# A change to a kernel

A Trainium2 kernel in Tile for eight cores. Each change is traced through the code before it is run; then its result is given, and at the end why.

## The inputs

From the reference program:

~~~python
kernel_name = 'mk_xattn_ffn_d1_seqx_r8_cacaa6'
~~~

The reference program's inputs, by name, type and shape, before any split over the cores:

~~~text
x: bfloat16 [128, 64, 128]
ctx_1024: bfloat16 [128, 64, 128]
L0_xattn_w: bfloat16 [1, 1, 128]
L0_xattn_u: bfloat16 [1, 1, 128]
L0_ffn_Ws1: bfloat16 [128, 512]
L0_ffn_bs1: bfloat16 [512]
L0_ffn_Ws2: bfloat16 [256, 128]
L0_ffn_bs2: bfloat16 [128]
L0_ffn_We1: bfloat16 [12, 128, 768]
L0_ffn_be1: bfloat16 [12, 768]
L0_ffn_We2: bfloat16 [12, 384, 128]
L0_ffn_be2: bfloat16 [12, 128]
L0_ffn_Wr: bfloat16 [128, 12]
L0_ffn_br: bfloat16 [12]
~~~

## The kernel

This version passes the check below.

~~~python
import concourse.tile as tile
from concourse import mybir, bass
from concourse.libnrt import PhysicalAddress, logical_to_physical_core_id
from concourse.replica_groups import get_dma_mask_from_physical
dt = mybir.dt
AF = mybir.ActivationFunctionType
OP = mybir.AluOpType
AX = mybir.AxisListType
F32, BF, FH = dt.float32, dt.bfloat16, dt.float16
E, CAP, TAU = 12, 256, 1.5
def input_shard_spec():
    s = ("core_a", "core_b", "hbm")
    return {"x": (s, None, None), "ctx_1024": (s, None, None)}
def kernel(tc, ins, outs):
    nc = tc.nc
    V, A, T, G = nc.vector, nc.scalar, nc.tensor, nc.gpsimd
    out = outs[0]
    with (
        tc.tile_pool(name="sb", bufs=1) as sb,
        tc.tile_pool(name="wk", bufs=2) as wk,
        tc.tile_pool(name="pacc", bufs=1, space=bass.MemoryType.PSUM) as pacc,
        tc.tile_pool(name="ps", bufs=6, space=bass.MemoryType.PSUM) as ps,
    ):
        def bank(shape, dtype=F32):
            return ps.tile(shape, dtype, name="bk", tag="bk")
        c_sb = [sb.tile([128, 4, 128], BF, name="c_sb%d" % h) for h in range(2)]
        x_sb = [sb.tile([128, 4, 128], BF, name="x_sb%d" % h) for h in range(2)]
        tokv = lambda t: t.rearrange("b t d -> (b t) d").rearrange("(h p k) d -> h p k d", h=2, k=4)
        wu = sb.tile([128, 2], BF, name="wu")
        A.preload_act_table_set("natural_log_exp_and_others")
        nc.sync.dma_start(c_sb[0][:], tokv(ins["ctx_1024"])[0])
        nc.sync.dma_start(wu[:, 0:1], ins["L0_xattn_w"].rearrange("a b c -> c (a b)"))
        nc.sync.dma_start(wu[:, 1:2], ins["L0_xattn_u"].rearrange("a b c -> c (a b)"))
        nc.sync.dma_start(c_sb[1][:], tokv(ins["ctx_1024"])[1])
        nc.sync.dma_start(x_sb[0][:], tokv(ins["x"])[0])
        nc.sync.dma_start(x_sb[1][:], tokv(ins["x"])[1])
        wr = sb.tile([128, E], BF, name="wr")
        nc.sync.dma_start(wr[:], ins["L0_ffn_Wr"][:])
        br = sb.tile([128, E], BF, name="br")
        nc.sync.dma_start(br[:], ins["L0_ffn_br"][:].unsqueeze(0).to_broadcast([128, E]))
        ws1 = sb.tile([128, 512], BF, name="ws1")
        nc.sync.dma_start(ws1[:], ins["L0_ffn_Ws1"][:])
        ws2 = sb.tile([128, 2, 128], BF, name="ws2")
        nc.sync.dma_start(ws2[:], ins["L0_ffn_Ws2"].rearrange("(p c) d -> p c d", c=2))
        bs1 = sb.tile([128, 2, 2], BF, name="bs1")
        nc.sync.dma_start(bs1[:], ins["L0_ffn_bs1"].rearrange("(a p c) -> p a c", a=2, c=2))
        be1 = sb.tile([E, 768], BF, name="be1")
        nc.sync.dma_start(be1[:], ins["L0_ffn_be1"][:])
        brow = sb.tile([128, 13, 128], BF, name="brow")
        w1 = sb.tile([128, E, 768], BF, name="w1")
        w2 = sb.tile([128, E, 3, 128], BF, name="w2")
        for q in range(4):
            s = slice(3 * q, 3 * q + 3)
            nc.sync.dma_start(w1[:, s, :], ins["L0_ffn_We1"][s].rearrange("e d h -> d e h"))
            nc.sync.dma_start(w2[:, s], ins["L0_ffn_We2"][s].rearrange("e (p c) d -> p e c d", c=3))
        ones = sb.tile([128, 128], BF, name="ones")
        ident = sb.tile([128, 128], BF, name="ident")
        V.memset(ones[:], 1.0)
        G.affine_select(ident[:], ones[:], [[1, 128]], OP.is_equal, 0.0, base=0, channel_multiplier=-1)
        W = sb.tile([128, 9, 128], BF, name="W")
        G.tensor_copy(W[:, 3, :], ident[:])
        G.tensor_copy(W[:, 5, :], ident[:])
        V.memset(brow[:].rearrange("p a b -> p (a b)").bitcast(F32), 0.0)
        onf = sb.tile([128, 256], F32, name="onf")
        V.memset(onf[:], 1.0)
        eps = sb.tile([128, 1], F32, name="eps")
        V.memset(eps[:], 1e-5)
        idx = sb.tile([128, 208], dt.uint16, name="idx")
        V.memset(idx[:, 192:208], 0)
        nc.sync.dma_start(brow[0:1, 0:12, :], ins["L0_ffn_be2"][:].unsqueeze(0))
        nc.sync.dma_start(brow[0:1, 12, :], ins["L0_ffn_bs2"][:].unsqueeze(0))
        U = sb.tile([128, 128], BF, name="U")
        G.affine_select(U[:], ones[:], [[1, 128]], OP.is_gt, 0.0, base=0, channel_multiplier=-1)
        io12 = sb.tile([128, E], F32, name="io12")
        G.iota(io12[:], [[1, E]], base=0, channel_multiplier=0, allow_small_or_imprecise_dtypes=True)
        vals = [sb.tile([128, 2, 8], FH, name="vals%d" % h) for h in range(2)]
        for h in range(2):
            G.iota(vals[h][:, 0, :], [[0, 2], [128, 4]], base=1 + 512 * h, channel_multiplier=1, allow_small_or_imprecise_dtypes=True)
        io128 = sb.tile([128, 128, 8], FH, name="io128")
        G.iota(io128[:], [[1, 128], [0, 8]], base=0, channel_multiplier=0, allow_small_or_imprecise_dtypes=True)
        R = sb.tile([128, 8, 8, 16], FH, name="R")
        G.tensor_copy(R[:], ident[:].rearrange("p (m q) -> p m q", m=8).unsqueeze(2).to_broadcast([128, 8, 8, 16]))
        iof = sb.tile([128, 1024], FH, name="iof")
        G.iota(iof[:], [[1, 1024]], base=0, channel_multiplier=0, allow_small_or_imprecise_dtypes=True)
        PE, ACT, DVE = mybir.EngineType.PE, mybir.EngineType.Activation, mybir.EngineType.DVE
        with tc.manual_schedule(engines={PE, ACT, DVE}):
            warm = bank([128, 512])
            for _ in range(12):
                T.matmul(warm[:, 0:128], ones[:], ones[:], start=True, stop=True)
            ewp = sb.tile([128, 5], F32, name="ewp")
            dk = sb.tile([128, 256], F32, name="dk")
            acc = pacc.tile([128, 8, 128], F32, name="acc")
            S = [sb.tile([128, 4, 2, 128], BF, name="S%d" % h) for h in range(2)]
            FF = [sb.tile([128, 258], BF, name="FF%d" % h) for h in range(2)]
            GG = [sb.tile([128, 258], BF, name="GG%d" % h) for h in range(2)]
            xT = [sb.tile([128, 4, 128], BF, name="xT%d" % h) for h in range(2)]
            xTa = sb.tile([128, 8, 128], BF, name="xTa")
            t = {}
            def tl(name, h, shape, dtype=F32):
                t[name, h] = sb.tile(shape, dtype, name="%s_%d" % (name, h))
                return t[name, h]
            def turn(h):
                t["cT", h] = bank([128, 4, 128], BF)
                for b in range(4):
                    T.transpose(t["cT", h][:, b, :], c_sb[h][:, b, :], ident[:])
            def addx(h):
                T.matmul(acc[:, 4 * h:4 * h + 4, :], ident[:], x_sb[h][:], start=True, stop=False, skip_group_check=True)
            def ek(h):
                A.activation(S[h][:, :, 0, :], t["cT", h][:], AF.Exp)
            def pv(h):
                V.tensor_tensor(S[h][:, :, 1, :], t["cT", h][:], S[h][:, :, 0, :], OP.mult)
            def zs(h):
                z = t["z", h] = bank([128, 2, 256])
                for d in range(2):
                    for b in range(4):
                        T.matmul(z[:, d, :], W[:, b if d == 0 else 3 - b, :], S[h][:, b, :, :], start=(b == 0), stop=(b == 3))
            def scan(h):
                z = t["z", h]
                V.tensor_tensor_scan(FF[h][:, 1:257], dk[:], z[:, 0, :], 0.0, OP.mult, OP.add)
                V.tensor_tensor_scan(GG[h][:, 255::-1], dk[:], z[:, 1, ::-1], 0.0, OP.mult, OP.add)
                V.memset(FF[h][:, 0:256:16], 0.0)
                V.memset(GG[h][:, 16:258:16], 0.0)
            def stats(h, tag, src):
                st = tl("st" + tag, h, [128, 4, 6])
                mv = tl("mv" + tag, h, [128, 4, 2])
                for b in range(4):
                    V.bn_stats(st[:, b, :], src(b))
                for b in range(4):
                    V.bn_aggr(mv[:, b, :], st[:, b, :])
            def rstd(h, tag):
                rs = tl("rs" + tag, h, [128, 4])
                A.activation(rs[:], t["mv" + tag, h][:, :, 1], AF.Ln, bias=eps[:])
                A.activation(rs[:], rs[:], AF.Exp, scale=-0.5)
            def er(h):
                rs, mv = t["rs1", h], t["mv1", h]
                rn, mr, e = tl("rn", h, [128, 4]), tl("mr", h, [128, 4]), tl("er", h, [128, 4, 128])
                G.tensor_scalar(rn[:], rs[:], -1.0, None, OP.mult)
                G.tensor_tensor(mr[:], mv[:, :, 0], rs[:], OP.mult)
                for b in range(4):
                    A.activation(e[:, b, :], x_sb[h][:, b, :], AF.Exp, bias=mr[:, b:b + 1], scale=rn[:, b:b + 1])
            def loc(h, s):
                o = t["o%d" % s, h] = bank([128, 4, 128])
                for m in range(4):
                    T.matmul(o[:], S[h][:, m, s, :], W[:, 4 - m:8 - m, :], start=(m == 0), stop=False)
            def car(h, s):
                o = t["o%d" % s, h]
                T.matmul(o[:], FF[h][:, 128 * s:128 * s + 128], W[:, 5:9, :], start=False, stop=False)
                T.matmul(o[:], GG[h][:, 1 + 128 * s:129 + 128 * s], W[:, 0:4, :], start=False, stop=True)
            def den(h):
                d2 = tl("d2", h, [128, 4, 128])
                V.scalar_tensor_tensor(d2[:], t["er", h][:], 1.0, t["o0", h][:], OP.add, OP.mult)
            def inv(h):
                d2 = t["d2", h]
                A.activation(d2[:], d2[:], AF.Ln)
                A.activation(d2[:], d2[:], AF.Exp, scale=-1.0)
            def res(h):
                V.tensor_tensor(tl("res", h, [128, 4, 128], BF)[:], t["o1", h][:], t["d2", h][:], OP.mult)
            def add(h):
                r = t["res", h]
                xb = t["xb", h] = [bank([128, 2, 128]) for _ in range(2)]
                for i in range(2):
                    T.matmul(xb[i][:], ident[:], x_sb[h][:, 2 * i:2 * i + 2, :], start=True, stop=False)
                for i in range(2):
                    T.matmul(xb[i][:], ident[:], r[:, 2 * i:2 * i + 2, :], start=False, stop=True)
                T.matmul(acc[:, 4 * h:4 * h + 4, :], ident[:], r[:], start=False, stop=False, skip_group_check=True)
            def stats2(h):
                stats(h, "2", lambda b: t["xb", h][b // 2][:, b % 2, :])
            def apply(h):
                rs, mv, xb = t["rs2", h], t["mv2", h], t["xb", h]
                nm, xf = tl("nm", h, [128, 4]), tl("xf", h, [128, 4, 128], BF)
                V.scalar_tensor_tensor(nm[:], mv[:, :, 0], -1.0, rs[:], OP.mult, OP.mult)
                xp = t["xp", h] = bank([128, 4, 128], BF)
                for b in (0, 2, 1, 3):
                    if b >= 2:
                        A.activation(xf[:, b, :], xb[1][:, b - 2, :], AF.Identity, bias=nm[:, b:b + 1], scale=rs[:, b:b + 1])
                    else:
                        V.tensor_scalar(xf[:, b, :], xb[0][:, b, :], rs[:, b:b + 1], nm[:, b:b + 1], OP.mult, OP.add)
            def turn2(h):
                for b in (0, 2, 1, 3):
                    T.transpose(t["xp", h][:, b, :], t["xf", h][:, b, :], ident[:])
            def evac(h):
                V.tensor_copy(xT[h][:], t["xp", h][:])
                G.tensor_copy(xTa[:, 4 * h:4 * h + 4, :], xT[h][:])
            def logit(h):
                lp = t["lp", h] = bank([128, 4, E])
                for b in range(4):
                    T.matmul(lp[:, b, :], xT[h][:, b, :], wr[:], start=True, stop=True)
            def top(h):
                lg, m8, mi = tl("lg", h, [128, 4, E]), tl("m8", h, [128, 4, 8]), tl("mi", h, [128, 4, 8], dt.uint32)
                V.tensor_tensor(lg[:], t["lp", h][:], br[:].unsqueeze(1).to_broadcast([128, 4, E]), OP.add)
                for b in range(4):
                    V.max(m8[:, b, :], lg[:, b, :])
                for b in range(4):
                    V.max_index(mi[:, b, :], m8[:, b, :], lg[:, b, :])
            def onehot(h):
                ix, oh, mk = tl("ix", h, [128, 2, 4]), tl("oh", h, [128, 2, 4, E], BF), tl("mk", h, [128, 4, E], BF)
                V.tensor_copy(ix[:].rearrange("p k b -> p b k"), t["mi", h][:, :, 0:2])
                V.tensor_tensor(oh[:], io12[:].unsqueeze(1).unsqueeze(1).to_broadcast([128, 2, 4, E]), ix[:].unsqueeze(3).to_broadcast([128, 2, 4, E]), OP.is_equal)
                V.tensor_tensor(mk[:], oh[:, 0], oh[:, 1], OP.add)
            def weights(h):
                m8 = t["m8", h]
                ed, e1, wt = tl("ed", h, [128, 4]), tl("e1", h, [128, 4]), tl("wt", h, [128, 2, 4])
                G.tensor_tensor(ed[:], m8[:, :, 1], m8[:, :, 0], OP.subtract)
                A.activation(ed[:], ed[:], AF.Exp, scale=1.0 / TAU)
                A.activation(e1[:], ed[:], AF.Ln, bias=1.0)
                A.activation(wt[:, 0, :], e1[:], AF.Exp, scale=-1.0)
                G.tensor_tensor(wt[:, 1, :], wt[:, 0, :], ed[:], OP.mult)
                G.tensor_copy(vals[h][:, 1, :], wt[:].rearrange("p k b -> p (k b)"))
            def cumul(h):
                mk = t["mk", h]
                cum = t["cum", h] = bank([128, 4, E])
                if h:
                    for b in range(4):
                        T.matmul(cum[:], ones[:], t["mk", 0][:, b:b + 1, :].to_broadcast([128, 4, E]), start=(b == 0), stop=False)
                T.matmul(cum[:], U[:], mk[:], start=(h == 0), stop=False)
                for k in range(1, 4):
                    T.matmul(cum[:, k:4, :], ones[:], mk[:, 0:4 - k, :], start=False, stop=(k == 3))
            def place(h):
                tmp, qv, tt = tl("tmp", h, [128, 2, 4, E]), tl("qv", h, [128, 2, 4]), tl("tt", h, [128, 2, 4])
                lo, hi = tl("lo", h, [128, 2, 4], FH), tl("hi", h, [128, 2, 4], FH)
                V.tensor_tensor(tmp[:], t["cum", h][:].unsqueeze(1).to_broadcast([128, 2, 4, E]), t["oh", h][:], OP.mult)
                V.reduce_sum(qv[:], tmp[:], AX.X)
                V.tensor_scalar(tt[:], qv[:], 128.0, None, OP.is_ge)
                V.scalar_tensor_tensor(lo[:], tt[:], -128.0, qv[:], OP.mult, OP.add)
                V.scalar_tensor_tensor(hi[:], t["ix", h][:], 2.0, tt[:], OP.mult, OP.add)
            def spread(h):
                lo, hi = (t[n, h][:].rearrange("p k b -> p (k b)").unsqueeze(1) for n in ("lo", "hi"))
                am, eq, Bm = tl("am", h, [128, 128, 8], FH), tl("eq", h, [128, 24, 8], FH), tl("Bm", h, [128, 2, 24, 8], FH)
                V.tensor_tensor(eq[:], io128[:, 0:24, :], hi.to_broadcast([128, 24, 8]), OP.is_equal)
                V.tensor_tensor(am[:], io128[:], lo.to_broadcast([128, 128, 8]), OP.is_equal)
                V.tensor_tensor(Bm[:], eq[:].unsqueeze(1).to_broadcast([128, 2, 24, 8]), vals[h][:].unsqueeze(2).to_broadcast([128, 2, 24, 8]), OP.mult)
            def slots(h):
                for j in range(8):
                    T.matmul(tp[:], t["am", h][:, :, j], t["Bm", h][:, :, :, j], start=(h + j == 0), stop=(h + j == 8))
            turn(0)
            for j in range(4):
                A.activation(ewp[:, j:j + 1], wu[:, 0:1], AF.Exp, scale=float(j + 1))
            A.activation(ewp[:, 4:5], wu[:, 1:2], AF.Exp)
            ek(0)
            A.activation(dk[:], onf[:], AF.Copy, scale=ewp[:, 3:4])
            for blk, j in ((2, 0), (1, 1), (0, 2), (4, 4)):
                V.tensor_scalar(W[:, blk, :], ident[:], ewp[:, j:j + 1], None, OP.mult)
            pv(0)
            V.tensor_copy(W[:, 6:9, :], W[:, 2::-1, :])
            V.memset(dk[:, ::16], 0.0)
            turn(1)
            zs(0)
            addx(0)
            ek(1)
            pv(1)
            stats(0, "1", lambda b: x_sb[0][:, b, :])
            rstd(0, "1")
            loc(0, 0)
            scan(0)
            zs(1)
            er(0)
            car(0, 0)
            loc(0, 1)
            car(0, 1)
            stats(1, "1", lambda b: x_sb[1][:, b, :])
            rstd(1, "1")
            den(0)
            scan(1)
            inv(0)
            er(1)
            addx(1)
            loc(1, 0)
            car(1, 0)
            res(0)
            den(1)
            add(0)
            loc(1, 1)
            car(1, 1)
            inv(1)
            stats2(0)
            rstd(0, "2")
            res(1)
            add(1)
            apply(0)
            turn2(0)
            stats2(1)
            rstd(1, "2")
            evac(0)
            logit(0)
            top(0)
            apply(1)
            turn2(1)
            onehot(0)
            cumul(0)
            weights(0)
            place(0)
            evac(1)
            logit(1)
            spread(0)
            top(1)
            tp = bank([128, 2, 24])
            slots(0)
            onehot(1)
            cumul(1)
            weights(1)
            place(1)
            spread(1)
            slots(1)
            t16 = sb.tile([128, 24], FH, name="t16")
            V.tensor_scalar(t16[:], tp[:, 0, :], -1.0, 0.0, OP.add, OP.max)
            ip = bank([128, 192])
            for m in range(8):
                T.matmul(ip[:, m::8], R[:, m, :, :].rearrange("p a q -> p (a q)"), t16[:], start=True, stop=True)
            V.tensor_copy(idx[:, 0:192], ip[:])
        tk = sb.tile([128, 24], F32, name="tk")
        V.tensor_scalar(tk[:], tp[:, 0, :], -1.0, None, OP.add)
        tw = sb.tile([128, 24], F32, name="tw")
        V.tensor_copy(tw[:], tp[:, 1, :])
        cols = bank([128, 512])
        for i in range(6):
            o = (i // 3) * 384 + i % 3
            T.matmul(cols[:, 12 * i:12 * i + 12], be1[:, o:o + 382:3], ident[0:E, 0:E], start=True, stop=True)
        bcol = sb.tile([128, 72], F32, name="bcol")
        V.tensor_copy(bcol[:], cols[:, 0:72])
        b1 = lambda i, e: bcol[:, 12 * i + e:12 * i + e + 1]
        bsc = sb.tile([128, 2, 2], F32, name="bsc")
        V.tensor_copy(bsc[:], bs1[:])
        for h in range(2):
            acts = wk.tile([128, 2, 512], BF, name="acts")
            for c in range(2):
                pa, pg = bank([128, 512]), bank([128, 512])
                T.matmul(pg[:], ws1[:, 256 + c:512:2], xT[h][:], start=True, stop=True)
                T.matmul(pa[:], ws1[:, c:256:2], xT[h][:], start=True, stop=True)
                gl = wk.tile([128, 512], BF, name="gls")
                A.activation(gl[:], pg[:], AF.Gelu, bias=bsc[:, 1, c:c + 1])
                V.scalar_tensor_tensor(acts[:, c, :], pa[:], bsc[:, 0, c:c + 1], gl[:], OP.add, OP.mult)
            T.matmul(acc[:, 4 * h:4 * h + 4, :], ones[:], brow[:, 12:13, :].to_broadcast([128, 4, 128]), start=False, stop=False, skip_group_check=True)
            for b in range(4):
                for c in range(2):
                    T.matmul(acc[:, 4 * h + b, :], acts[:, c, 128 * b:128 * b + 128], ws2[:, c, :], start=False, stop=False, skip_group_check=True)
        xflat = xTa[:].rearrange("p b q -> p (b q)")
        def up(e):
            xg = wk.tile([128, 258], BF, name="xg", bufs=3)
            G.indirect_copy(xg[:], xflat, idx[:, 16 * e:16 * e + 17], True)
            act = wk.tile([128, 3, CAP], BF, name="act", bufs=3)
            for c in range(3):
                hp = bank([128, 2, CAP])
                T.matmul(hp[:, 1, :], w1[:, e, 384 + c:768:3], xg[:, :CAP], start=True, stop=True)
                T.matmul(hp[:, 0, :], w1[:, e, c:384:3], xg[:, :CAP], start=True, stop=True)
                gl = wk.tile([128, CAP], BF, name="gl", bufs=4)
                A.activation(gl[:], hp[:, 1, :], AF.Gelu, bias=b1(3 + c, e))
                V.scalar_tensor_tensor(act[:, c, :], hp[:, 0, :], b1(c, e), gl[:], OP.add, OP.mult)
            return act
        def down(e, act):
            yp = bank([128, 2, 128])
            yw = wk.tile([128, 2, 128], BF, name="yw", bufs=3)
            for t in range(2):
                T.matmul(yp[:, t, :], ones[:], brow[:, e, :], start=True, stop=False)
                for c in range(3):
                    T.matmul(yp[:, t, :], act[:, c, 128 * t:128 * t + 128], w2[:, e, c, :], start=False, stop=(c == 2))
            for t in range(2):
                A.activation(yw[:, t, :], yp[:, t, :], AF.Copy, scale=tw[:, 2 * e + t:2 * e + t + 1])
            return yw
        def combine(e, yw):
            for t in range(2):
                cm = wk.tile([128, 1024], BF, name="cm", bufs=4)
                V.tensor_scalar(cm[:], iof[:], tk[:, 2 * e + t:2 * e + t + 1], None, OP.is_equal)
                for b in range(8):
                    T.matmul(acc[:, b, :], cm[:, 128 * b:128 * b + 128], yw[:, t, :], start=False, stop=(e == E - 1 and t == 1), skip_group_check=True)
        acts, yws = {}, {}
        for e in range(E + 2):
            if e < E:
                acts[e] = up(e)
            if 1 <= e <= E:
                yws[e - 1] = down(e - 1, acts.pop(e - 1))
            if e >= 2:
                combine(e - 2, yws.pop(e - 2))
        o = sb.tile([128, 2, 512], BF, name="o")
        A.activation(o[:, 0, :], acc[:, 0:4, :].rearrange("p b d -> p (b d)"), AF.Copy)
        V.tensor_copy(o[:, 1, :], acc[:, 4:8, :].rearrange("p b d -> p (b d)"))
        every = [sb.tile([128, 2, 512], BF, name="every%d" % q) for q in range(7)]
        outv = out.rearrange("b t d -> (b t) d").rearrange("(r h p k) d -> r p h (k d)", r=8, h=2, p=128)
        with tc.collective(replica_groups=[list(range(8))], shared_outs=[t[:] for t in every], sems=7) as cc:
            for arm in tc.SwitchCoreId([mybir.EngineType.Pool, mybir.EngineType.SP]):
                r = arm.logical % 8
                here = arm.pa.phys
                cores = [logical_to_physical_core_id(arm.logical - r + q, arm.node_id_4) for q in range(8)]
                if r == 0:
                    cc.wait_entry_barrier(synchronizes=[t[:] for t in every])
                    nc.sync.dma_start(outv[0], o[:])
                    for q in range(1, 8):
                        inc = bin(get_dma_mask_from_physical(cores[q], here)).count("1")
                        cc.wait_inc(cc.sems[q - 1], inc, acquire=[every[q - 1][:]])
                        nc.sync.dma_start(outv[q], every[q - 1][:])
                else:
                    to = PhysicalAddress.from_phys(cores[0], node_id=arm.node_id_4)
                    cc.remote_dma(every[r - 1][:], o[:], remote_sem=cc.sems[r - 1],
                                  pid=to.pnc, routing_id=to.rid, dma_engine_mask=get_dma_mask_from_physical(here, cores[0]))
~~~

## The check

Each version is built for the chip and then run in the instruction-level simulator with its race detector on. The run must end, and the outputs must be finite and agree with the reference within bounds. A version can fail by a data race, a semaphore race, a deadlock, NaN or inf, wrong values, a read of memory that it has not written, or a refusal by the build. The simulator fills memory that was never written with NaN and refuses most reads of bytes that still belong to an earlier tile. Tile gives a tile its slot at its first write; tiles of one tag take their slots in the order in which the code first writes them, while other ready work may be reordered; a deadlock over slots is found when the kernel is built.

## Change 1, to the kernel above

~~~diff
--- before.py
+++ after.py
@@ -36,8 +36,6 @@
         nc.sync.dma_start(x_sb[1][:], tokv(ins["x"])[1])
         wr = sb.tile([128, E], BF, name="wr")
         nc.sync.dma_start(wr[:], ins["L0_ffn_Wr"][:])
-        br = sb.tile([128, E], BF, name="br")
-        nc.sync.dma_start(br[:], ins["L0_ffn_br"][:].unsqueeze(0).to_broadcast([128, E]))
         ws1 = sb.tile([128, 512], BF, name="ws1")
         nc.sync.dma_start(ws1[:], ins["L0_ffn_Ws1"][:])
         ws2 = sb.tile([128, 2, 128], BF, name="ws2")
@@ -46,7 +44,7 @@
         nc.sync.dma_start(bs1[:], ins["L0_ffn_bs1"].rearrange("(a p c) -> p a c", a=2, c=2))
         be1 = sb.tile([E, 768], BF, name="be1")
         nc.sync.dma_start(be1[:], ins["L0_ffn_be1"][:])
-        brow = sb.tile([128, 13, 128], BF, name="brow")
+        brow = sb.tile([128, 14, 128], BF, name="brow")
         w1 = sb.tile([128, E, 768], BF, name="w1")
         w2 = sb.tile([128, E, 3, 128], BF, name="w2")
         for q in range(4):
@@ -68,6 +66,7 @@
         idx = sb.tile([128, 208], dt.uint16, name="idx")
         V.memset(idx[:, 192:208], 0)
         nc.sync.dma_start(brow[0:1, 0:12, :], ins["L0_ffn_be2"][:].unsqueeze(0))
+        nc.sync.dma_start(brow[0:1, 13, 0:E], ins["L0_ffn_br"][:].unsqueeze(0))
         nc.sync.dma_start(brow[0:1, 12, :], ins["L0_ffn_bs2"][:].unsqueeze(0))
         U = sb.tile([128, 128], BF, name="U")
         G.affine_select(U[:], ones[:], [[1, 128]], OP.is_gt, 0.0, base=0, channel_multiplier=-1)
@@ -82,11 +81,11 @@
         G.tensor_copy(R[:], ident[:].rearrange("p (m q) -> p m q", m=8).unsqueeze(2).to_broadcast([128, 8, 8, 16]))
         iof = sb.tile([128, 1024], FH, name="iof")
         G.iota(iof[:], [[1, 1024]], base=0, channel_multiplier=0, allow_small_or_imprecise_dtypes=True)
+        bsc = sb.tile([128, 2, 2], F32, name="bsc")
+        G.tensor_copy(bsc[:], bs1[:])
         PE, ACT, DVE = mybir.EngineType.PE, mybir.EngineType.Activation, mybir.EngineType.DVE
         with tc.manual_schedule(engines={PE, ACT, DVE}):
             warm = bank([128, 512])
-            for _ in range(12):
-                T.matmul(warm[:, 0:128], ones[:], ones[:], start=True, stop=True)
             ewp = sb.tile([128, 5], F32, name="ewp")
             dk = sb.tile([128, 256], F32, name="dk")
             acc = pacc.tile([128, 8, 128], F32, name="acc")
@@ -157,37 +156,39 @@
                 V.tensor_tensor(tl("res", h, [128, 4, 128], BF)[:], t["o1", h][:], t["d2", h][:], OP.mult)
             def add(h):
                 r = t["res", h]
-                xb = t["xb", h] = [bank([128, 2, 128]) for _ in range(2)]
-                for i in range(2):
-                    T.matmul(xb[i][:], ident[:], x_sb[h][:, 2 * i:2 * i + 2, :], start=True, stop=False)
-                for i in range(2):
-                    T.matmul(xb[i][:], ident[:], r[:, 2 * i:2 * i + 2, :], start=False, stop=True)
+                xb = t["xb", h] = [bank([128, 1, 128]), bank([128, 3, 128])]
+                for i, bs in ((1, slice(1, 4)), (0, slice(0, 1))):
+                    T.matmul(xb[i][:], ident[:], x_sb[h][:, bs, :], start=True, stop=False)
+                for i, bs in ((1, slice(1, 4)), (0, slice(0, 1))):
+                    T.matmul(xb[i][:], ident[:], r[:, bs, :], start=False, stop=True)
                 T.matmul(acc[:, 4 * h:4 * h + 4, :], ident[:], r[:], start=False, stop=False, skip_group_check=True)
             def stats2(h):
-                stats(h, "2", lambda b: t["xb", h][b // 2][:, b % 2, :])
+                stats(h, "2", lambda b: t["xb", h][b > 0][:, max(b - 1, 0), :])
             def apply(h):
                 rs, mv, xb = t["rs2", h], t["mv2", h], t["xb", h]
                 nm, xf = tl("nm", h, [128, 4]), tl("xf", h, [128, 4, 128], BF)
                 V.scalar_tensor_tensor(nm[:], mv[:, :, 0], -1.0, rs[:], OP.mult, OP.mult)
                 xp = t["xp", h] = bank([128, 4, 128], BF)
-                for b in (0, 2, 1, 3):
-                    if b >= 2:
-                        A.activation(xf[:, b, :], xb[1][:, b - 2, :], AF.Identity, bias=nm[:, b:b + 1], scale=rs[:, b:b + 1])
+                for b in range(4):
+                    if b:
+                        A.activation(xf[:, b, :], xb[1][:, b - 1, :], AF.Identity, bias=nm[:, b:b + 1], scale=rs[:, b:b + 1])
                     else:
                         V.tensor_scalar(xf[:, b, :], xb[0][:, b, :], rs[:, b:b + 1], nm[:, b:b + 1], OP.mult, OP.add)
             def turn2(h):
-                for b in (0, 2, 1, 3):
+                for b in range(4):
                     T.transpose(t["xp", h][:, b, :], t["xf", h][:, b, :], ident[:])
             def evac(h):
                 V.tensor_copy(xT[h][:], t["xp", h][:])
                 G.tensor_copy(xTa[:, 4 * h:4 * h + 4, :], xT[h][:])
             def logit(h):
+                lp = t["lp", h]
+                for b in range(4):
+                    T.matmul(lp[:, b, :], xT[h][:, b, :], wr[:], start=False, stop=(b == 3))
+            def prelogit(h):
                 lp = t["lp", h] = bank([128, 4, E])
-                for b in range(4):
-                    T.matmul(lp[:, b, :], xT[h][:, b, :], wr[:], start=True, stop=True)
+                T.matmul(lp[:], ones[:], brow[:, 13:14, 0:E].to_broadcast([128, 4, E]), start=True, stop=False)
             def top(h):
-                lg, m8, mi = tl("lg", h, [128, 4, E]), tl("m8", h, [128, 4, 8]), tl("mi", h, [128, 4, 8], dt.uint32)
-                V.tensor_tensor(lg[:], t["lp", h][:], br[:].unsqueeze(1).to_broadcast([128, 4, E]), OP.add)
+                lg, m8, mi = t["lp", h], tl("m8", h, [128, 4, 8]), tl("mi", h, [128, 4, 8], dt.uint32)
                 for b in range(4):
                     V.max(m8[:, b, :], lg[:, b, :])
                 for b in range(4):
@@ -199,13 +200,11 @@
                 V.tensor_tensor(mk[:], oh[:, 0], oh[:, 1], OP.add)
             def weights(h):
                 m8 = t["m8", h]
-                ed, e1, wt = tl("ed", h, [128, 4]), tl("e1", h, [128, 4]), tl("wt", h, [128, 2, 4])
-                G.tensor_tensor(ed[:], m8[:, :, 1], m8[:, :, 0], OP.subtract)
-                A.activation(ed[:], ed[:], AF.Exp, scale=1.0 / TAU)
-                A.activation(e1[:], ed[:], AF.Ln, bias=1.0)
-                A.activation(wt[:, 0, :], e1[:], AF.Exp, scale=-1.0)
-                G.tensor_tensor(wt[:, 1, :], wt[:, 0, :], ed[:], OP.mult)
-                G.tensor_copy(vals[h][:, 1, :], wt[:].rearrange("p k b -> p (k b)"))
+                ed = tl("ed", h, [128, 4])
+                G.tensor_tensor(ed[:], m8[:, :, 0], m8[:, :, 1], OP.subtract)
+                A.activation(ed[:], ed[:], AF.Tanh, scale=0.5 / TAU)
+                G.tensor_scalar(vals[h][:, 1, 0:4], ed[:], 0.5, 0.5, OP.mult, OP.add)
+                G.tensor_scalar(vals[h][:, 1, 4:8], ed[:], -0.5, 0.5, OP.mult, OP.add)
             def cumul(h):
                 mk = t["mk", h]
                 cum = t["cum", h] = bank([128, 4, E])
@@ -227,11 +226,22 @@
                 lo, hi = (t[n, h][:].rearrange("p k b -> p (k b)").unsqueeze(1) for n in ("lo", "hi"))
                 am, eq, Bm = tl("am", h, [128, 128, 8], FH), tl("eq", h, [128, 24, 8], FH), tl("Bm", h, [128, 2, 24, 8], FH)
                 V.tensor_tensor(eq[:], io128[:, 0:24, :], hi.to_broadcast([128, 24, 8]), OP.is_equal)
-                V.tensor_tensor(am[:], io128[:], lo.to_broadcast([128, 128, 8]), OP.is_equal)
+                (V if h else G).tensor_tensor(am[:], io128[:], lo.to_broadcast([128, 128, 8]), OP.is_equal)
                 V.tensor_tensor(Bm[:], eq[:].unsqueeze(1).to_broadcast([128, 2, 24, 8]), vals[h][:].unsqueeze(2).to_broadcast([128, 2, 24, 8]), OP.mult)
             def slots(h):
                 for j in range(8):
                     T.matmul(tp[:], t["am", h][:, :, j], t["Bm", h][:, :, :, j], start=(h + j == 0), stop=(h + j == 8))
+            bcol = sb.tile([128, 72], F32, name="bcol")
+            def bias():
+                cols = bank([128, 512])
+                for i in range(6):
+                    o = (i // 3) * 384 + i % 3
+                    T.matmul(cols[:, 12 * i:12 * i + 12], be1[:, o:o + 382:3], ident[0:E, 0:E], start=True, stop=True)
+                V.tensor_copy(bcol[:], cols[:, 0:72])
+            def warmup(n):
+                for _ in range(n):
+                    T.matmul(warm[:, 0:128], ones[:], ones[:], start=True, stop=True)
+            warmup(18)
             turn(0)
             for j in range(4):
                 A.activation(ewp[:, j:j + 1], wu[:, 0:1], AF.Exp, scale=float(j + 1))
@@ -244,6 +254,7 @@
             V.tensor_copy(W[:, 6:9, :], W[:, 2::-1, :])
             V.memset(dk[:, ::16], 0.0)
             turn(1)
+            warmup(5)
             zs(0)
             addx(0)
             ek(1)
@@ -266,6 +277,7 @@
             addx(1)
             loc(1, 0)
             car(1, 0)
+            bias()
             res(0)
             den(1)
             add(0)
@@ -277,29 +289,32 @@
             res(1)
             add(1)
             apply(0)
+            prelogit(0)
             turn2(0)
             stats2(1)
             rstd(1, "2")
+            A.preload_act_table_set("gelu_and_others")
             evac(0)
             logit(0)
+            apply(1)
             top(0)
-            apply(1)
+            prelogit(1)
             turn2(1)
+            weights(0)
             onehot(0)
             cumul(0)
-            weights(0)
-            place(0)
             evac(1)
             logit(1)
+            place(0)
+            top(1)
+            weights(1)
+            tp = bank([128, 2, 24])
+            onehot(1)
             spread(0)
-            top(1)
-            tp = bank([128, 2, 24])
-            slots(0)
-            onehot(1)
             cumul(1)
-            weights(1)
             place(1)
             spread(1)
+            slots(0)
             slots(1)
             t16 = sb.tile([128, 24], FH, name="t16")
             V.tensor_scalar(t16[:], tp[:, 0, :], -1.0, 0.0, OP.add, OP.max)
@@ -311,15 +326,7 @@
         V.tensor_scalar(tk[:], tp[:, 0, :], -1.0, None, OP.add)
         tw = sb.tile([128, 24], F32, name="tw")
         V.tensor_copy(tw[:], tp[:, 1, :])
-        cols = bank([128, 512])
-        for i in range(6):
-            o = (i // 3) * 384 + i % 3
-            T.matmul(cols[:, 12 * i:12 * i + 12], be1[:, o:o + 382:3], ident[0:E, 0:E], start=True, stop=True)
-        bcol = sb.tile([128, 72], F32, name="bcol")
-        V.tensor_copy(bcol[:], cols[:, 0:72])
         b1 = lambda i, e: bcol[:, 12 * i + e:12 * i + e + 1]
-        bsc = sb.tile([128, 2, 2], F32, name="bsc")
-        V.tensor_copy(bsc[:], bs1[:])
         for h in range(2):
             acts = wk.tile([128, 2, 512], BF, name="acts")
             for c in range(2):
~~~

### Trace

1. The hunks in order.
   - `br` and its broadcast DMA go. `brow` grows from 13 to 14 rows of 128 bf16, and a DMA fills `brow[0:1, 13, 0:E]`.
   - `bsc` moves ahead of the schedule, onto `G`.
   - The 12 warm matmuls become `warmup(18)` and `warmup(5)`.
   - `xb` is split as 1 and 3 blocks instead of 2 and 2; `stats2`, `apply` and `turn2` follow that.
   - `prelogit` opens the bank `lp` with the bias, `logit` accumulates into it, and `top` reads `lp` in PSUM.
   - `weights` uses Tanh and writes `vals[h][:, 1, 0:4]` and `[4:8]`.
   - `am` for h=0 moves to `G`.
   - `bcol`/`cols` move into the schedule as `bias()`.
   - The call order changes late in the schedule, a preload of the gelu set is added, and `slots(0)` moves down.

2. Bias row. `V.memset(brow[:].rearrange("p a b -> p (a b)").bitcast(F32), 0.0)` takes the whole tile: 14·128 bf16 = 3584 bytes = 896 fp32 words, so row 13 is zeroed on all partitions. The DMA then writes 12 elements on partition 0; its source `unsqueeze(0)` is [1,12] and its destination is [1,12]. The overlap with the memset is a write-after-write that Tile tracks. Partitions 1 to 127 hold zeros, so a matmul of `ones` with row 13 yields br in every output partition. The old code added br to the fp32 sum; the new code adds the product to br in fp32. Could a top-2 choice flip? Adding the two terms in the other order gives the same fp32 sum up to the array's internal accumulation, so it closes.

3. `lp` accumulation. `prelogit` writes `lp[:]`, 48 fp32 columns (192 bytes), with `start=True`. That clears the bank's bits and sets those 48. `logit` writes `lp[:, b, :]` for b=0..3 with `start=False`, each adding onto its 12 columns. Could another `start=True` clear those bits in between? Between `prelogit(0)` and `logit(0)` PE runs only `turn2(0)`, into `xp`; between `prelogit(1)` and `logit(1)` it runs `turn2(1)` into `xp1` and `cumul(0)` into `cum0`. The Trainium skill's PSUM page limits the clear to the bank that holds the output, and live tiles have separate banks, so the partial sum survives. The stop lands only on b=3. `cumul` has the same shape: it starts over `cum[:]` and stops on `cum[:, 3:4, :]`, without `skip_group_check`.

4. `top` on PSUM. `V.max(m8[:, b, :], lg[:, b, :])` has one PSUM input of 12 fp32 values and an SBUF output. `V.max_index` takes `m8` from SBUF and `lp` from PSUM: one PSUM tensor, within the limit the PSUM page gives for VectorE. `weights` on `G` reads `m8` and its own `ed`, both in SBUF. No later line looks up `"lg"`.

5. `xb` indexing. `b > 0` picks list index 0 or 1, and `max(b - 1, 0)` gives 0,0,1,2. `apply` reads `xb[0][:, 0]` on V for b=0 and `xb[1][:, 0..2]` on ACT for b=1..3. `add` fills `xb[1]` from blocks 1:4 and `xb[0]` from 0:1, each start then stop. Bytes: 3·128·4 = 1536, inside a 2 KiB bank. V and ACT read different banks.

6. Slots, with six for tag `bk` and two banks for `acc`. First writes run: warm, cT0, cT1, z0, o0(0), z1. That is six without any release. The seventh, o1(0) at `loc(0, 1)`, needs a free slot: warm ended at `warmup(5)`, cT0 at `pv(0)`, cT1 at `pv(1)`, all earlier in their queues. `loc(1, 0)` comes after `den(0)` and `scan(1)`. At `bias()` the live ones are o1(0), o0(1) and cols; cols ends with its own copy, queued on DVE before `res(0)`. `add(0)` adds two, after `res(0)` and `den(1)`. Then come o1(1), two for xb(1), and lp0: with xb(0) at most five, since `res(1)` precedes `add(1)`. `turn2(0)` takes xp0 after `apply(0)` reads block 0 of xb(0): at most five live. Later lp0, lp1, xp1 and cum0 coexist, then cum1, tp and ip. Six are never exceeded.

7. Queue cycles in the new order.
   - DVE runs `evac(0)`, `apply(1)`, `top(0)`, `onehot(0)`, `evac(1)`, `place(0)`, `top(1)`, `onehot(1)`, `spread(0)`, `place(1)`, `spread(1)`.
   - PE runs `logit(0)`, `prelogit(1)`, `turn2(1)`, `cumul(0)`, `logit(1)`, `cumul(1)`, `slots(0)`, `slots(1)`.
   - ACT runs `apply(1)`, Tanh 0, Tanh 1.

   Does `evac(1)` on DVE wait for a PE item behind something that needs later DVE work? It needs `turn2(1)`, which needs `apply(1)`: earlier. `cumul(0)` needs `onehot(0)`, before `evac(1)`. Tanh 0 needs G's subtract, which needs `top(0)`. `Bm` in `spread(0)` needs `vals[0]` after Tanh 0, already reachable. `place(1)` needs `cumul(1)`, which needs `onehot(1)`. `slots(0)` needs G's `am`, which needs `lo` from `place(0)`. Every edge points backward in program order, so no cycle appears.

8. Weights. The old weight is 1/(1+exp((m1−m0)/TAU)), a sigmoid of (m0−m1)/TAU, which equals 0.5+0.5·tanh((m0−m1)/(2·TAU)). The new subtract has the operands reversed and the scale is `0.5 / TAU`, so it matches; the second weight is 0.5−0.5·tanh. The flatten `p k b -> p (k b)` puts k=0 at 0:4 and k=1 at 4:8. All eight are written before `Bm`.

9. Tables. `A.preload_act_table_set("gelu_and_others")` follows the last Ln/Exp of `rstd(1, "2")`; Identity, Tanh, Copy and Gelu follow. The Trainium skill does not list Tanh in that set; its ScalarE page says a back-end pass puts a load before an activation that needs one, so a miss costs time.

10. GpSimd operands. `am` for h=0 reads `io128` and `lo` and writes fp16, all SBUF. `bsc` is an SBUF copy from `bs1`. `vals` is an SBUF write. None touches PSUM. Whether the builder admits `is_equal` in a Pool `tensor_tensor` is not stated by the Trainium skill; a small risk remains.

11. Names. `tp` is assigned before `slots(0)`; its start falls at h+j=0 and its stop at h=1, j=7. `bcol` is written by `bias()` before `b1` uses it, and `cols` is read only in columns 0:72, all written by six matmuls of 12. `warm` is never read. The SBUF growth is 256 bytes for `brow`, against the dropped `br`, `lg`, `e1` and `wt`.

12. Weighing. No fault was found on any schedule. The riskiest new access is the accumulation into `lp` across `prelogit` and `logit`, closed by `start=True` over all 48 columns with nothing else opening that bank. What remains is legality of the Pool compare and the Vector max on PSUM, where no rule against them was met. The forecast is a pass.

Verdict before the run: it passes the check (chance of passing: 86 in 100).

### Result

The version was refused by the build.

~~~text
AssertionError: tensor_tensor on nc.gpsimd: is_equal with in0 dt.float16, in1 dt.float16 and out dt.float16 has no Pool-engine datapath: with a floating-point out the Pool engine runs only pow, or add, subtract and mult on floating-point inputs (neuron-cc: NCC_IBIR766 "the Pool engine only supports pow/add/subtract/mult for float TensorTensor", or NCC_IXCG966 / NCC_IXCG083 when in0 is a 32- or 64-bit integer); use nc.vector.tensor_tensor
~~~

## Trying a fix

The message refuses a `tensor_tensor` on `nc.gpsimd`: `is_equal` with both inputs and the output in fp16. With a floating-point output the Pool engine runs only pow, or add, subtract and mult on floating-point inputs. The line is the one for `am` in `spread`, which the change made `(V if h else G)`. At h=0 it picks `G`; `io128`, `lo` and `am` are all `FH`, the three dt.float16 of the message. Step 10 left this open as a small risk. The other `tensor_tensor` calls on `G` are subtract and mult, and no second comparison goes there in that form. The one-hot must be built by an engine that has the compare. VectorE already runs this expression at h=1, so only the engine choice is undone.

~~~diff
--- before.py
+++ after.py
@@ -227,5 +227,5 @@
                 am, eq, Bm = tl("am", h, [128, 128, 8], FH), tl("eq", h, [128, 24, 8], FH), tl("Bm", h, [128, 2, 24, 8], FH)
                 V.tensor_tensor(eq[:], io128[:, 0:24, :], hi.to_broadcast([128, 24, 8]), OP.is_equal)
-                (V if h else G).tensor_tensor(am[:], io128[:], lo.to_broadcast([128, 128, 8]), OP.is_equal)
+                V.tensor_tensor(am[:], io128[:], lo.to_broadcast([128, 128, 8]), OP.is_equal)
                 V.tensor_tensor(Bm[:], eq[:].unsqueeze(1).to_broadcast([128, 2, 24, 8]), vals[h][:].unsqueeze(2).to_broadcast([128, 2, 24, 8]), OP.mult)
             def slots(h):
~~~

Both halves now use the compare that the passing kernel ran on VectorE. The `am` of h=0 needs only `lo` from `place(0)`, earlier in the same queue, and `slots(0)` comes later on TensorE, so no cycle or extra PSUM bank appears. Bytes in SBUF are unchanged. The refusal may have hidden another: the fp16 outputs of `G.tensor_scalar`, the accumulation into `lp`, or Tanh beside the gelu set. None shows a fault on reading, so a pass is likely. Chance of passing: 85 in 100.

The patched version passed the check.

The run confirms that the build admits the patched version and that its outputs pass; it was not run on a chip. The patch cures the fault. It gives up the move of the h=0 `am` to `G`; the rest of the change stays, and no other place needs mending. The forecast says that `am` "needs only `lo`": it also reads `io128`, which `G.iota` fills earlier.

## Why change 1 failed

The deciding rule comes from the build's message: a Pool `tensor_tensor` with a floating-point output admits a short list of arithmetic operations, and a comparison is not among them. Before the change, `am` was computed by `V.tensor_tensor` for both halves, so the choice of engine kept the comparison within the rule.

On a chip. The build refuses this version, so no program exists and nothing reaches a chip.

The trace in hindsight. Step 10 met the right operation and left it open with "a small risk remains". Step 12 then weighed it as "no rule against them was met", so the absence of a known rule served as a pass.

The printed code offered a warning. Before the change every `tensor_tensor` comparison ran on `V`, in `onehot` and `spread`, while Pool's `tensor_tensor` calls were only subtract and mult. Pool's `is_equal` appeared only as the comparison of `affine_select`, a different instruction. That pattern shows no precedent; the exact list appears only in the message.

Step 6 has one slip, on the safe side: it lets lp0 coexist with cum0, although `cumul(0)` needs `onehot(0)`, which follows the last read of lp0 in `top(0)`. Its conclusion that the slots suffice is borne out by the patched version, which keeps `bias()` and the new call order and passes.

To carry over. When a change moves an instruction to Pool, check the operation together with its dtypes, not only the memories: a `tensor_tensor` compare such as `is_equal` with a floating-point output is refused there, while pow, and add, subtract and mult on floating-point inputs, are admitted.
